# A change to a kernel

A Trainium2 kernel in raw Bass. Each change is traced through the code before it is run; then its result is given, and at the end why.

## The inputs

The reference program's inputs, by name, type and shape:

~~~text
x: float32 [16, 128, 128]
cond_1024: float32 [16, 128]
L0_cond_Wx: float32 [128, 512]
L0_cond_Wh: float32 [128, 512]
L0_cond_b: float32 [512]
L0_attn_W_theta: float32 [32, 128]
L0_attn_W_phi: float32 [32, 128]
L0_attn_W_g: float32 [128, 128]
L0_cond2_Wx: float32 [128, 512]
L0_cond2_Wh: float32 [128, 512]
L0_cond2_b: float32 [512]
L0_ffn_W1: float32 [128, 512]
L0_ffn_b1: float32 [512]
L0_ffn_W2: float32 [512, 128]
L0_ffn_b2: float32 [128]
~~~

## The kernel

This version passes the check below. Parts that the changes do not touch are left out, as marked.

~~~python
import math
from contextlib import ExitStack
import concourse.bass as bass
from concourse import mybir
def build(nc, x, cond, l1_wx, l1_wh, l1_b, w_theta, w_phi, w_g,
          l2_wx, l2_wh, l2_b, f_w1, f_b1, f_w2, f_b2, out):
    f32 = mybir.dt.float32
    bf16 = mybir.dt.bfloat16
    f16 = mybir.dt.float16
    ALU = mybir.AluOpType
    ACT = mybir.ActivationFunctionType
    NB, T, D = x.shape
    H = D
    LAT = w_theta.shape[0]
    P = 128
    CH = P // NB
    NCH = T // CH
    ITER = NCH // 2
    STEPS = 2 * CH
    NJ = f_w1.shape[1] // P
    WARM1 = [0, 0, 0, 0, 1, 3, 1, 3]
    WARM2 = [1, 1, 0, 1, 1, 1, 1, 1]
    GI, GF, GO, GG = range(4)
    GATES = [GF, GG, GI, GO]
    GINNER = [GG, GI]
    SC_OUT = 1.0 / math.sqrt(D)
    Z_UNIT = 2.0 ** 10
# ... lines 28 to 31 left out
    with ctx:
        def sb(name, shape, dt=f32):
            return ctx.enter_context(nc.sbuf_tensor(name, shape, dt))
# ... lines 35 to 39 left out
        xT = sb("xT", [P, NCH + 1, P])
# ... lines 41 to 44 left out
        ones = sb("ones", [P, P])
        wx = [sb(f"wx{n}", [P, 4 * H]) for n in (1, 2)]
        wh = [sb(f"wh{n}", [P, 4 * H]) for n in (1, 2)]
        bias = [sb(f"bias{n}", [P, 4 * H]) for n in (1, 2)]
# ... lines 49 to 54 stand in the diff
        w_inv = sb("w_inv", [P, 1])
        units = sb("units", [P, 2])
        exponent = sb("exponent", [P, 1], i32)
        scale = [sb(f"scale{n}", [P, 4]) for n in (1, 2)]
        unit_fill = [sb(f"unit_fill{n}", [P, NB]) for n in (1, 2)]
        ogate_h = sb("ogate_h", [P, NB])
        wh_parts = [sb(f"wh_parts{n}", [P, 2, 4 * H], f16) for n in (1, 2)]
        wh_rest = sb("wh_rest", [P, 4 * H])
        whf = [sb(f"whf{n}", [P, H]) for n in (1, 2)]
        wtp = sb("wtp", [P, 2, D])
        wg_rows = sb("wg_rows", [P, D])
        proj = sb("proj", [P, 2, D])
        w1 = sb("w1", [P, NJ * P])
# ... lines 68 to 70 left out
        fgate = sb("fgate", [P, NB])
        ogate = sb("ogate", [P, NB])
        scan = sb("scan", [P, 98])
        h_hi = sb("h_hi", [P, STEPS, NB], f16)
        h_lo = sb("h_lo", [P, STEPS, NB], f16)
# ... lines 76 to 79 left out
        ring = sb("ring", [P, STEPS, NB])
        hist = sb("hist", [P, NCH, P])
        rows = sb("rows", [P, 2, 2 * D])
        rows_t = sb("rows_t", [P, NB, 2 * D])
        rows0 = sb("rows0", [P, D])
        proj_at = sb("proj_at", [P, D])
        queries = sb("queries", [P, 2 * P])
        batch_of = sb("batch_of", [NB, P])
        same_batch = sb("same_batch", [P, 2 * P])
        scores = sb("scores", [P, 2 * P])
        p_batch = sb("p_batch", [P, NB, D])
        relu = sb("relu", [P, NJ, P])
        y_sb = sb("y_sb", [P, 2, D])
        gibank = [ps("gibank0"), ps("gibank1")]
        fobank = [ps("fobank0"), ps("fobank1")]
        cell = ps("cell")
        bankU, bankV, bankY = ps("bankU"), ps("bankV"), ps("bankY")
        c_scan, tanhc = cell[:, 0:3 * NB], cell[:, 3 * NB:4 * NB]
        c_psum = c_scan.rearrange("p (b k) -> p b k", k=3)[:, :, 2]
        scan_mul, scan_add = scan[:, 0:3 * NB], scan[:, 3 * NB + 1:6 * NB + 1]
        gi_slots = scan[:, 2:6 * NB + 2].rearrange("p (g b k) -> p g b k", g=2, k=3)[:, :, :, 0]
        fc_slots = scan_add.rearrange("p (b k) -> p b k", k=3)[:, :, 2]
        ident_ready = sem("ident_ready")
        weights2_loaded = sem("weights2_loaded")
        cond_loaded = sem("cond_loaded")
        rows_loaded = [sem("rows_loaded0"), sem("rows_loaded1")]
        x_transposed = sem("x_transposed")
        xT_kept = sem("xT_kept")
        cond_transposed = sem("cond_transposed")
        wtp_cleared = sem("wtp_cleared")
        bias1_cleared = sem("bias1_cleared")
        attn_w_loaded = sem("attn_w_loaded")
        proj_ready = sem("proj_ready")
        consts_ready = sem("consts_ready")
        scan_set = sem("scan_set")
        wx_ready = sem("wx_ready")
        wh_ready = sem("wh_ready")
        bias_ready = sem("bias_ready")
        wx1_loaded = sem("wx1_loaded")
        wh1_loaded = sem("wh1_loaded")
        bias1_loaded = sem("bias1_loaded")
        bias2_cleared = sem("bias2_cleared")
        set2_ready = sem("set2_ready")
        h0_kept = sem("h0_kept")
        rows_kept = sem("rows_kept")
        f_ready = [sem("f_ready1"), sem("f_ready2")]
        gi_ready = [sem("gi_ready1"), sem("gi_ready2")]
        o_ready = [sem("o_ready1"), sem("o_ready2")]
# ... lines 128 to 131 left out
        scale_made = [sem("scale_made1"), sem("scale_made2")]
        top_ready = [sem("top_ready1"), sem("top_ready2")]
        wh2_loaded = sem("wh2_loaded")
# ... lines 135 to 141 left out
        parts_ready = [sem("parts_ready1"), sem("parts_ready2")]
# ... lines 143 to 148 left out
        batch_ready = sem("batch_ready")
# ... lines 150 to 168 left out
        def gate_cols(g):
            return slice(g * H, (g + 1) * H)
# ... lines 171 to 173 left out
            return scale[layer][:, 0:1]
        def w_unit(layer):
            return scale[layer][:, 1:2]
        def h_back(layer):
# ... lines 178 to 198 stand in the diff
        def at(eng, value):
            return value if isinstance(value, int) else eng.snap(value)
# ... lines 201 to 209 stand in the diff
            def move_rows(c, slot):
                sp.wait_ge(rows_kept, c + 3)
                sp.dma_start(rows_t[c * CH:(c + 1) * CH, :, :], rows[:, slot, :]).then_inc(rows_moved[slot], 16)
            for c in range(NCH):
                if c < NCH - 1:
                    sp.wait_ge(x_transposed, c + 1)
                    sp.dma_start(x_rows[:, c % 2, :], x_ctb[min(c + 2, NCH - 1)]).then_inc(rows_loaded[c % 2], 16)
# ... lines 217 to 219 left out
            sp.sem_inc(y_stored[0], 16)
            sp.sem_inc(y_stored[1], 32)
            for slot in range(2):
                sp.sem_inc(xres_loaded[slot], 16)
                sp.sem_inc(xin_loaded[slot], 16)
            sp.wait_ge(x2_done, NB // 4)
            def bring(i, half):
                c = i * 2 + half
                sp.wait_ge(y_ready, c)
                sp.dma_start(xres[:, half:half + 1, :], x2T[:, bass.ds(c, 1), :]).then_inc(xres_loaded[half], 16)
                sp.wait_ge(x2_projected, c)
                sp.dma_start(xin[:, 1 - half:2 - half, :], x2T[:, bass.ds(c + 1, 1), :]
                             ).then_inc(xin_loaded[1 - half], 16)
            def store(c, slot, count):
                sp.wait_ge(y_copied, count + 1)
                sp.dma_start(out_tb[c], y_sb[:, slot, :]).then_inc(y_stored[slot], 16)
            sp.dma_start(xres[:, 1, :], x2T[:, 1, :]).then_inc(xres_loaded[1], 16)
            store(0, 0, 2)
            with sp.Fori(1, ITER) as i:
                bring(i, 0)
                c1 = sp.snap(i * 2 - 1)
                sp.wait_ge(y_copied, c1 + 3)
                sp.dma_start(out_tb[bass.ds(c1, 1)].rearrange("o t b d -> (o t) b d"), y_sb[:, 1, :]
                             ).then_inc(y_stored[1], 16)
                bring(i, 1)
                c2 = sp.snap(i * 2)
                sp.wait_ge(y_copied, c2 + 3)
                sp.dma_start(out_tb[bass.ds(c2, 1)].rearrange("o t b d -> (o t) b d"), y_sb[:, 0, :]
                             ).then_inc(y_stored[0], 16)
# ... lines 249 to 255 stand in the diff
            pool.wait_ge(ident_ready, 1)
            nc.gpsimd.affine_select(out=ident[:], in_=ident[:], compare_op=ALU.not_equal, fill=1.0, base=0,
                                    pattern=[[-1, P]], channel_multiplier=1).then_inc(ident_ready, 1)
            nc.gpsimd.memset(wtp[:], 0.0).then_inc(wtp_cleared, 1)
# ... lines 260 to 263 left out
            nc.gpsimd.memset(bias[1][:], 0.0).then_inc(bias2_cleared, 1)
            pool.wait_ge(bias2_cleared, 1)
            pool.dma_start(bias[1][0:1, :], l2_b.unsqueeze(0)).then_inc(weights2_loaded, 16)
            pool.dma_start(wx[1][:], l2_wx).then_inc(weights2_loaded, 16)
            pool.dma_start(wh[1][:], l2_wh).then_inc(wh2_loaded, 16)
            pool.dma_start(w1[:], f_w1).then_inc(weights2_loaded, 16)
            pool.dma_start(w2[:], f_w2.rearrange("(j p) d -> p j d", p=P)).then_inc(weights2_loaded, 16)
            pool.dma_start(b1[:], f_b1.rearrange("(j p) -> p j", p=P),
# ... lines 272 to 290 stand in the diff
        def _(pe):
            def gate_out(p, g):
                if g in (GF, GO):
                    c0 = P * (g == GO)
                    return fobank[p][:, c0:c0 + P]
                return gibank[p][:, 0:2 * P].rearrange("p (t g b) -> p t g b", g=2, b=NB)[:, :, GINNER.index(g), :]
            def step_out(p, t, g):
                if g in (GF, GO):
                    c0 = P * (g == GO) + NB * t
                    return fobank[p][:, c0:c0 + NB]
                c0 = (2 * t + GINNER.index(g)) * NB
                return gibank[p][:, c0:c0 + NB]
            def moving(tile, g):
                return tile if g in (GF, GO) else tile.rearrange("p (t b) -> p t b", b=NB)
            def bias_gate(layer, p, g):
                return nc.tensor.matmul(gate_out(p, g), bias[layer][:, gate_cols(g)],
                                        moving(ones[:, :], g),
                                        start=g in (GF, GG), stop=False, skip_group_check=True)
            def project_gate(layer, p, g, tile):
                return nc.tensor.matmul(gate_out(p, g), wx[layer][:, gate_cols(g)], moving(tile, g),
                                        start=False, stop=False, skip_group_check=True)
            def keep_warm(bank, n):
                for _ in range(n):
                    nc.tensor.matmul(bank[:, :], warm_w[:], warm_x[:], start=True, stop=True)
            def initial(layer, g):
                return nc.tensor.matmul(step_out(0, 0, g), wh[layer][:, gate_cols(g)], h0[:], start=False,
                                        stop=True, skip_group_check=True)
            def add_zeros(n):
# ... lines 319 to 328 stand in the diff
                        for part in range(2):
                            last = nc.tensor.matmul(step_out(p, t, g), wh_parts[layer][:, part, gate_cols(g)],
                                                    h[:, (s - 1) % STEPS, :],
                                                    start=False, stop=True, skip_group_check=True)
                    return last
                pe.wait_ge(h_ready[layer], count)
                nc.tensor.matmul(step_out(p, t, GF), whf[layer][:], ring[:, (s - 1) % STEPS, :],
                                 start=False, stop=True, skip_group_check=True).then_inc(f_ready[layer], 1)
                pe.wait_ge(hi_ready[layer], count)
                passes(h_hi, [GG, GI])
# ... lines 339 to 380 stand in the diff
            nc.tensor.transpose(bankY[:, P:2 * P], wg_rows[:], ident[:]).then_inc(proj_ready, 1)
            pe.wait_ge(ring_cleared, 2)
            def row_products(half, bank):
                nc.tensor.matmul(bank[:, 0:2 * D], ring[:, CH * half:CH * half + CH, :].rearrange("p t b -> p (t b)"),
                                 proj[:].rearrange("p a n -> p (a n)"), start=True, stop=True).then_inc(rows_ready, 1)
            def score_products(c0, keys, q0, n):
                return nc.tensor.matmul(bankY[:, 2 * P + c0:2 * P + c0 + n], keys, queries[:, q0:q0 + n],
                                        start=True, stop=True)
# ... lines 389 to 399 stand in the diff
                    for g in (GATES[0:1], GATES[1:])[t]:
                        bias_gate(0, 1 - p, g)
                if t == 2:
                    pe.wait_ge(xT_kept, i * 2 + (p + 2))
                    nc.tensor.matmul(bankU[:, 0:2 * P], proj_at[:], first_two, start=True, stop=True
                                     ).then_inc(queries_ready, 1)
                if t == 4:
                    pe.wait_ge(queries_kept, i * 2 + (p + 1))
                    pe.wait_ge(rows_kept, i * 2 + (p + 2))
                    score_products(0, ring[:, CH * (1 - p):CH * (2 - p), :].rearrange("p t b -> p (t b)"), 0, 2 * P
                                   ).then_inc(scores_ready, 1)
                if t in (2, 3):
                    rhs = xT[:, bass.ds(i * 2 + (p + 1), 1), :].rearrange("p c n -> p (c n)")
                    for g in (GATES[0:1], GATES[1:])[t - 2]:
                        project_gate(0, 1 - p, g, rhs)
# ... lines 415 to 431 stand in the diff
                    beside1(i, s)
            pe.wait_ge(set2_ready, SET2)
            for g in GATES:
                bias_gate(1, 0, g)
# ... lines 436 to 438 left out
            row_products(1, bankU)
            for g in GATES:
                initial(1, g)
            pe.wait_ge(scores_kept, NCH + 1)
            pe.wait_ge(rows_kept, NCH + 2)
            early_attention(rows[:, 0, D:2 * D], 0, 0, P).then_inc(early_attn_ready, 1)
            pe.wait_ge(x2_first, 1)
            project_gate(1, 0, GF, x2T[:, 0, :]).then_inc(f_ready[1], 1)
            project_gate(1, 0, GG, x2T[:, 0, :])
            project_gate(1, 0, GI, x2T[:, 0, :]).then_inc(gi_ready[1], 1)
            pe.wait_ge(f_done[1], 1)
            project_gate(1, 0, GO, x2T[:, 0, :]).then_inc(o_ready[1], 1)
            pe.sem_inc(x2_projected, 1)
            pe.wait_ge(parts_ready[1], PARTS[1])
            def outer_pair(q):
                if q >= 2:
                    pe.wait_ge(p_kept, q - 1)
                for k in range(2):
                    last = nc.tensor.matmul(OUTER_BANKS[q % len(OUTER_BANKS)][:, P * k:P * k + P],
                                            rows_t[:, 2 * q + k, 0:D], rows_t[:, 2 * q + k, D:2 * D],
                                            start=True, stop=True)
                last.then_inc(outer_ready, 1)
            hist_b = hist[:, 2:NCH, :].rearrange("p c (t b) -> p b (c t)", b=NB)
            LATE = T - STEPS
            def attend_quad(q):
# ... lines 464 to 466 left out
                elif q == 1:
                    pe.wait_ge(p_kept, NB // 2)
                for k in range(4):
                    last = nc.tensor.matmul((bankV, bankY)[q % 2][:, LATE * k:LATE * k + LATE],
                                            p_batch[:, 4 * q + k, :],
                                            hist_b[:, 4 * q + k, :], start=True, stop=True)
                last.then_inc(late_attn_ready, 1)
            def ffn_up(half, j, bank=bankU):
                return nc.tensor.matmul(bank[:, P * j:P * j + P],
                                        w1[:, j * P:j * P + P],
                                        ring[:, CH * half:CH * half + CH, :].rearrange("p t b -> p (t b)"),
                                        start=True, stop=True)
            def ffn_down(j):
                return nc.tensor.matmul(bankY[:, 0:D], relu[:, j, :], w2[:, j, :], start=False, stop=(j == NJ - 1))
            def residual(x2):
                return nc.tensor.matmul(bankY[:, 0:D], x2, ident[:], start=True, stop=False)
            for s in range(STEPS):
                if s > 0:
                    step(1, s, s, filler=0)
                if s == 0:
                    nc.tensor.matmul(bankU[:, 0:D], hist[:, 0, :], proj[:, 1, :], start=True, stop=True
# ... lines 488 to 490 left out
                if s == 1:
                    for g in GATES:
                        bias_gate(1, 1, g)
                if s == 2:
# ... lines 495 to 498 left out
                    keep_warm(bankU, 1)
# ... lines 500 to 507 left out
                if s in (4, 5, 6, 7):
                    last = project_gate(1, 1, GATES[s - 4], x2T[:, 1, :])
                if s == 7:
                    last.then_inc(x2_projected, 1)
                if s in (7, 8, 9, 10):
                    attend_quad(s - 7)
                if s in (8, 9, 10, 11):
                    bias_gate(1, 0, GATES[s - 8])
                if s == 11:
                    for j in range(NJ):
                        last = ffn_up(0, j)
                    last.then_inc(hidden_ready, 2)
                if s == 12:
                    pe.wait_ge(x2_done, NB // 4)
                    residual(x2T[:, 0, :])
                    for g in GATES:
                        last = project_gate(1, 0, g, x2T[:, 2, :])
                    last.then_inc(x2_projected, 1)
# ... lines 526 to 533 left out
                if s >= 13:
                    keep_warm(bankV, 1 + 2 * (s == 15))
            with pe.Fori(1, ITER) as i:
                for s in range(STEPS):
                    p, t = s // CH, s % CH
                    step(1, s, i * STEPS + s)
# ... lines 540 to 543 left out
                    if t == 1:
                        for j in range(2, 4):
                            last = ffn_up(1 - p, j)
                        last.then_inc(hidden_ready, 1)
# ... lines 548 to 561 left out
                    if t in (2, 3, 6, 7):
                        g = {2: GF, 3: GG, 6: GI, 7: GO}[t]
                        bias_gate(1, 1 - p, g)
                        last = project_gate(1, 1 - p, g, xin[:, 1 - p, :])
                    if t == 7:
                        last.then_inc(x2_projected, 1)
                    keep_warm(bankV, WARM2[t])
# ... lines 569 to 574 left out
            for j in range(NJ):
# ... lines 576 to 579 left out
                last = ffn_down(j)
            last.then_inc(y_ready, 1)
        @block.scalar
        def _(act):
            act.dma_start(wh[0][:], l1_wh).then_inc(wh1_loaded, 16)
            act.dma_start(wx[0][:], l1_wx).then_inc(wx1_loaded, 16)
            act.wait_ge(ident_ready, 2)
            nc.scalar.activation(warm[:], ident[:, 0:1], ACT.Sigmoid)
# ... lines 588 to 608 stand in the diff
                                     ACT.Tanh, scale=0.5 / Z_UNIT).then_inc(scan_inputs[layer], 1)
                act.wait_ge(o_ready[layer], n1)
                nc.scalar.activation(ogate[:], fobank[p][:, P + NB * t:P + NB * t + NB],
                                     ACT.Sigmoid, scale=1.0 / Z_UNIT).then_inc(o_done[layer], 1)
                act.wait_ge(c_ready[layer], n1)
                nc.scalar.activation(tanhc, c_psum, ACT.Tanh,
                                     scale=0.5).then_inc(h_inputs[layer], 1)
            def keep_rows(slot, i, c, bank=bankY):
                act.wait_ge(rows_moved[slot], i * 16 + 16)
                act.wait_ge(rows_ready, c + 1)
                nc.scalar.copy(rows[:, slot, :], bank[:, 0:2 * D]).then_inc(rows_kept, 1)
            def beside1(i, s):
                p, t = s // CH, s % CH
                if t == 1:
                    c = at(act, i * 2 + (p + 1))
                    act.wait_ge(x_transposed, i * 2 + (p + 2))
                    nc.scalar.mul(xT[:, bass.ds(c, 1), :].rearrange("p c n -> p (c n)"),
                                  bankU[:, 0:P], Z_UNIT).then_inc(xT_kept, 1)
                if t == 2:
                    keep_rows(p, i, i * 2 + p)
                if t == 3:
# ... lines 630 to 639 stand in the diff
                    beside1(i, s)
            keep_rows(0, ITER, NCH, bankU)
            for s in range(STEPS):
                step(1, s, s)
                if s == 0:
                    act.wait_ge(rows0_ready, 1)
                    nc.scalar.copy(rows0[:], bankU[:, 0:D]).then_inc(rows0_kept, 1)
# ... lines 647 to 651 left out
            with act.Fori(1, ITER) as i:
                for s in range(STEPS):
                    step(1, s, i * STEPS + s)
            for j in (1, 3):
                act.wait_ge(hidden_ready, NCH + 1 + j)
                nc.scalar.activation(relu[:, j, :], UP_BANKS[j][:, P * j:P * j + P], ACT.Relu,
# ... lines 658 to 666 stand in the diff
            nc.vector.memset(hist[:, 0:2, :], 0.0).then_inc(ring_cleared, 1)
            nc.vector.memset(units[:, 0:1], 0.5 * W_LOW * 2.0 ** 5).then_inc(units_set, 1)
            nc.vector.memset(units[:, 1:2], 0.5 * W_LOW * 2.0 ** -5).then_inc(units_set, 1)
            nc.vector.memset(exponent[:], EXPONENT).then_inc(units_set, 1)
            dve.wait_ge(ident_ready, 2)
            nc.vector.tensor_copy(batch_of[:].rearrange("p (t b) -> p t b", b=NB),
                                  ident[0:NB, 0:NB].unsqueeze(1).broadcast_to([NB, CH, NB])).then_inc(batch_ready, 1)
            nc.vector.memset(scan[:], 1.0).then_inc(scan_set, 1)
# ... lines 675 to 727 stand in the diff
                                        op=ALU.mult).then_inc(scan_inputs[layer], 1)
                dve.wait_ge(scan_inputs[layer], n * 2 + 2)
                nc.vector.tensor_tensor_scan(out=c_scan, data0=scan_mul, data1=scan_add, initial=0.0,
                                             op0=ALU.mult, op1=ALU.add).then_inc(c_ready[layer], 1)
# ... lines 732 to 737 stand in the diff
                nc.vector.tensor_tensor(out=h_hi[:, s, :], in0=tanhc, in1=ogate_h[:],
                                        op=ALU.mult).then_inc(hi_ready[layer], 1)
# ... lines 740 to 745 stand in the diff
            def early_x2(c):
                dve.wait_ge(early_attn_ready, c + 1)
                nc.vector.scalar_tensor_tensor(out=x2T[:, c, :], in0=xT[:, c, :], scalar=1.0 / Z_UNIT,
                                               in1=bankV[:, P * c:P * c + P], op0=ALU.mult, op1=ALU.add
                                               ).then_inc(x2_first, 1)
            def beside1(i, s):
                p, t = s // CH, s % CH
                if t == 5:
                    dve.wait_ge(scores_ready, i * 2 + (p + 1))
                    keep_scores(2 * P)
                if t == CH - 1:
                    c = at(dve, i * 2 + p)
# ... lines 758 to 772 stand in the diff
                    beside1(i, s)
            dve.wait_ge(scores_ready, NCH + 1)
            keep_scores(P)
# ... lines 776 to 782 stand in the diff
                                               in0=late(xT)[:, 4 * q:4 * q + 4], scalar=1.0 / Z_UNIT,
                                               in1=(bankV, bankY)[q % 2][:, 0:4 * (T - STEPS)].rearrange(
                                                   "p (b c t) -> p b c t", b=4, t=CH),
                                               op0=ALU.mult, op1=ALU.add).then_inc(x2_done, 1)
            def late(tile):
                return tile[:, 2:NCH, :].rearrange("p c (t b) -> p b c t", b=NB)
            dve.sem_inc(y_copied, 2)
            dve.sem_inc(relu_done, 4)
            def relu_block(j, bank=bankU):
                nc.vector.tensor_scalar(relu[:, j, :], bank[:, P * j:P * j + P],
                                        b1[:, j:j + 1], 0.0, ALU.add, ALU.max).then_inc(relu_done, 1)
            for s in range(STEPS):
                step(1, s, s)
# ... lines 796 to 809 left out
                if s == 15:
                    dve.wait_ge(y_stored[0], 16)
                    dve.wait_ge(y_ready, 2)
                    nc.vector.tensor_tensor(out=y_sb[:, 0, :], in0=bankY[:, 0:D], in1=b2[:],
                                            op=ALU.add).then_inc(y_copied, 1)
            with dve.Fori(1, ITER) as i:
                for s in range(STEPS):
                    p, t = s // CH, s % CH
                    step(1, s, i * STEPS + s)
# ... lines 819 to 826 left out
                    if t == 6:
                        dve.wait_ge(y_stored[1 - p], i * 16 + 16)
                        dve.wait_ge(y_ready, c + 1)
                        nc.vector.tensor_tensor(out=y_sb[:, 1 - p, :], in0=bankY[:, 0:D], in1=b2[:],
# ... lines 831 to 836 left out
            nc.vector.tensor_tensor(out=y_sb[:, 1, :], in0=bankY[:, 0:D], in1=b2[:], op=ALU.add).then_inc(y_copied, 1)
# ... lines 838 to 855 left out
~~~

## The check

Each version is built for the chip and then run in the instruction-level simulator with its race detector on. The run must end, and the outputs must be finite and agree with the reference within bounds. A version can fail by a data race, a semaphore race, a deadlock, NaN or inf, wrong values, a read of memory that it has not written, or a refusal by the build. The simulator fills memory that was never written with NaN and refuses most reads of bytes that still belong to an earlier tile.

## Change 1, to the kernel above

~~~diff
--- before.py
+++ after.py
@@ -49,6 +49,7 @@
         cond_rows = sb("cond_rows", [NB, H])
         h0 = sb("h0", [P, NB])
         w_most = [sb(f"w_most{n}", [P, 1]) for n in (1, 2)]
+        w_halves = sb("w_halves", [P, 2])
         w_diag = sb("w_diag", [P, P])
         w_top = sb("w_top", [P, 1])
         w_pow = sb("w_pow", [P, 1])
@@ -178,21 +179,15 @@
             return scale[layer][:, 2:3]
         def pair_back(layer):
             return scale[layer][:, 3:4]
-        def split_wh(eng, e, layer):
-            done, w, parts = parts_ready[layer], wh[layer], wh_parts[layer]
-            e.tensor_scalar(whf[layer][:], w[:, gate_cols(GF)], w_unit(layer), None, ALU.mult).then_inc(done, 1)
-            e.tensor_scalar(parts[:, 0, :], w[:], w_unit(layer), None, ALU.mult).then_inc(done, 1)
-            if layer == 0:
-                eng.wait_ge(done, 2)
-                e.scalar_tensor_tensor(out=parts[:, 1, :], in0=w[:], scalar=w_unit(layer), in1=parts[:, 0, :],
-                                       op0=ALU.mult, op1=ALU.subtract).then_inc(done, 1)
-            else:
-                e.tensor_scalar(wh_rest[:], w[:], w_unit(layer), None, ALU.mult).then_inc(done, 1)
-                eng.wait_ge(done, 3)
-                e.tensor_tensor(out=parts[:, 1, :], in0=wh_rest[:], in1=parts[:, 0, :],
-                                op=ALU.subtract).then_inc(done, 1)
-        PARTS = [3, 4]
+        def part(layer, which, g):
+            return wh_parts[layer][:, which, gate_cols(g)]
+        def rest_of_first(g):
+            nc.vector.scalar_tensor_tensor(out=part(0, 1, g), in0=wh[0][:, gate_cols(g)], scalar=w_unit(0),
+                                           in1=part(0, 0, g), op0=ALU.mult, op1=ALU.subtract
+                                           ).then_inc(parts_ready[0], 1)
+        PARTS = [2 + 3, 3 + 2]
         SCALED = 10
+        SET2 = 1 + 2 + 1 + 1 + 1
         def clear_c(layer):
             nc.vector.memset(c_psum, 0.0).then_inc(c_cleared, 1)
             nc.vector.wait_ge(c_cleared, layer + 1)
@@ -201,9 +196,9 @@
         @block.sync
         def _(sp):
             sp.dma_start(x_rows[:, 0, :], x_ctb[0]).then_inc(rows_loaded[0], 16)
+            sp.dma_start(cond_rows[:], cond).then_inc(cond_loaded, 16)
             sp.wait_ge(bias1_cleared, 1)
             sp.dma_start(bias[0][0:1, :], l1_b.unsqueeze(0)).then_inc(bias1_loaded, 16)
-            sp.dma_start(cond_rows[:], cond).then_inc(cond_loaded, 16)
             sp.dma_start(x_rows[:, 1, :], x_ctb[1]).then_inc(rows_loaded[1], 16)
             sp.sem_inc(rows_moved[0], 32)
             sp.sem_inc(rows_moved[1], 16)
@@ -249,7 +244,6 @@
             store(NCH - 1, 1, NCH + 1)
             for slot in range(2):
                 sp.wait_ge(y_stored[slot], 16 * (NCH // 2 + 1 + slot))
-        SET2 = 1 + 2 + 1 + 1 + 1
         @block.gpsimd
         def _(pool):
             nc.gpsimd.memset(ident[:], 0.0).then_inc(ident_ready, 1)
@@ -272,19 +266,6 @@
                            allow_slow_non_contiguous=True).then_inc(weights2_loaded, 16)
             pool.dma_start(b2[:], f_b2.unsqueeze(0).broadcast_to([P, D])).then_inc(weights2_loaded, 16)
             nc.gpsimd.memset(x2T[:, NCH, :], 0.0).then_inc(set2_ready, 1)
-            pool.wait_ge(weights2_loaded, 96)
-            nc.gpsimd.tensor_scalar(wx[1][:, 0:3 * H], wx[1][:, 0:3 * H], Z_UNIT, None, ALU.mult).then_inc(set2_ready, 1)
-            nc.gpsimd.tensor_scalar(wx[1][:, gate_cols(GG)], wx[1][:, gate_cols(GG)], 2.0 * Z_UNIT, None,
-                                    ALU.mult).then_inc(set2_ready, 1)
-            nc.gpsimd.tensor_scalar(bias[1][:, gate_cols(GG)], bias[1][:, gate_cols(GG)], 2.0, None,
-                                    ALU.mult).then_inc(set2_ready, 1)
-            pool.wait_ge(scale_made[1], 1)
-            nc.gpsimd.tensor_scalar(wh[1][:, gate_cols(GG)], wh[1][:, gate_cols(GG)], 2.0, None,
-                                    ALU.mult).then_inc(set2_ready, 1)
-            pool.wait_ge(scale_made[1], SCALED)
-            nc.gpsimd.tensor_scalar(w1[:], w1[:], h_back(1), None, ALU.mult).then_inc(set2_ready, 1)
-            pool.wait_ge(set2_ready, SET2)
-            split_wh(pool, nc.gpsimd, 1)
         OUTER_BANKS = [bankU, bankY]
         UP_BANKS = [bankU, cell, gibank[0], fobank[0]]
         @block.tensor
@@ -319,10 +300,10 @@
                 for _ in range(n):
                     nc.tensor.matmul(bankV[:, :], zeros[:, 0:P], warm_x[:], start=False, stop=True,
                                      skip_group_check=True)
-            def top_product(layer, out):
-                pe.wait_ge(scale_made[layer], 2)
+            def top_product(layer, out, made=2):
+                pe.wait_ge(scale_made[layer], made)
                 nc.tensor.matmul(out, ones[:], w_diag[:], start=True, stop=True).then_inc(top_ready[layer], 1)
-            def step(layer, s, count, filler=1):
+            def step(layer, s, count, filler=1, o_parts=None):
                 p, t = s // CH, s % CH
                 def passes(h, gs):
                     for g in gs:
@@ -339,42 +320,46 @@
                 pe.wait_ge(lo_ready[layer], count)
                 passes(h_lo, [GG, GI]).then_inc(gi_ready[layer], 1)
                 add_zeros(filler)
+                if o_parts:
+                    pe.wait_ge(parts_ready[layer], o_parts)
                 pe.wait_ge(f_done[layer], count + 1)
                 passes(h_hi, [GO])
                 passes(h_lo, [GO]).then_inc(o_ready[layer], 1)
             first_two = hist[:, 0:2, :].rearrange("p c n -> p (c n)")
             pe.wait_ge(consts_ready, 1)
-            keep_warm(bankV, 4)
-            pe.wait_ge(consts_ready, 2)
+            keep_warm(bankV, 6)
             pe.wait_ge(ident_ready, 2)
             pe.wait_ge(rows_loaded[0], 16)
             nc.tensor.transpose(bankU[:, 0:P], x_rows[:, 0, :], ident[:]).then_inc(x_transposed, 1)
-            pe.wait_ge(batch_ready, 1)
-            nc.tensor.matmul(bankY[:, P:2 * P], batch_of[:], batch_of[:], start=True, stop=True)
-            keep_warm(bankV, 1)
             pe.wait_ge(cond_loaded, 16)
             nc.tensor.transpose(bankY[:, 0:NB], cond_rows[:], ident[0:NB, 0:NB]).then_inc(cond_transposed, 1)
-            keep_warm(bankV, 2)
+            pe.wait_ge(batch_ready, 1)
+            nc.tensor.matmul(fobank[1][:, 0:P], batch_of[:], batch_of[:], start=True, stop=True
+                             ).then_inc(cond_transposed, 1)
+            pe.wait_ge(consts_ready, 2)
+            pe.wait_ge(bias1_loaded, 16)
+            bias_gate(0, 0, GF)
+            pe.wait_ge(wh1_loaded, 16)
+            pe.wait_ge(h0_kept, 1)
+            initial(0, GF)
+            pe.wait_ge(bias_ready, 1)
+            bias_gate(0, 0, GG)
+            top_product(0, gibank[1][:, 0:P])
+            pe.wait_ge(xT_kept, 1)
+            pe.wait_ge(wx1_loaded, 16)
+            project_gate(0, 0, GF, xT[:, 0, :]).then_inc(f_ready[0], 1)
+            bias_gate(0, 0, GI)
+            initial(0, GI)
+            project_gate(0, 0, GI, xT[:, 0, :])
+            pe.wait_ge(wh_ready, 1)
+            initial(0, GG)
+            pe.wait_ge(wx_ready, 1)
+            project_gate(0, 0, GG, xT[:, 0, :]).then_inc(gi_ready[0], 1)
             nc.tensor.matmul(bankV[:, :], zeros[:, 0:P], warm_x[:], start=True, stop=True, skip_group_check=True)
-            pe.wait_ge(bias_ready, 1)
-            for g in GATES[0:3]:
-                bias_gate(0, 0, g)
-                if g == GF:
-                    pe.wait_ge(xT_kept, 1)
-                    pe.wait_ge(wx_ready, 1)
-                project_gate(0, 0, g, xT[:, 0, :])
-                if g == GF:
-                    pe.wait_ge(h0_kept, 1)
-                    pe.wait_ge(wh_ready, 1)
-                last = initial(0, g)
-                if g == GF:
-                    last.then_inc(f_ready[0], 1)
-                    top_product(0, gibank[1][:, 0:P])
-            last.then_inc(gi_ready[0], 1)
             pe.wait_ge(f_done[0], 1)
             bias_gate(0, 0, GO)
-            project_gate(0, 0, GO, xT[:, 0, :])
-            initial(0, GO).then_inc(o_ready[0], 1)
+            initial(0, GO)
+            project_gate(0, 0, GO, xT[:, 0, :]).then_inc(o_ready[0], 1)
             pe.wait_ge(attn_w_loaded, 48)
             nc.tensor.matmul(bankY[:, 0:P], wtp[:, 1, :], wtp[:, 0, :], start=True, stop=True)
             nc.tensor.matmul(bankY[:, 2 * P:3 * P], wtp[:, 0, :], wtp[:, 1, :], start=True, stop=True)
@@ -389,11 +374,15 @@
             def early_attention(values, c0, q0, n):
                 return nc.tensor.matmul(bankV[:, q0:q0 + n], values, scores[:, c0:c0 + n],
                                         start=False, stop=True, skip_group_check=True)
-            def beside1(i, s):
+            def beside1(i, s, first=False):
                 p, t = s // CH, s % CH
                 if t == 0:
                     pe.wait_ge(rows_loaded[1 - p], i * 16 + 16 * (p + 1))
                     nc.tensor.transpose(bankU[:, 0:P], x_rows[:, 1 - p, :], ident[:]).then_inc(x_transposed, 1)
+                if s == 2 and first:
+                    pe.wait_ge(rows_kept, 1)
+                    row_products(1, bankY)
+                if t == 0 and not (first and s == 0):
                     pe.wait_ge(rows_kept, i * 2 + (p + 1))
                     row_products(1 - p, bankY)
                 if t in (0, 1):
@@ -415,17 +404,17 @@
                 if t == 6:
                     pe.wait_ge(scores_kept, i * 2 + (p + 1))
                     early_attention(rows[:, p, D:2 * D], 0, 0, 2 * P)
+                if s == 5 and first:
+                    pe.wait_ge(scale_made[1], 5)
                 keep_warm(bankU, WARM1[t])
             for s in range(STEPS):
+                if s == 1:
+                    pe.wait_ge(parts_ready[0], 4)
                 if s > 0:
-                    if s == 1:
-                        pe.wait_ge(parts_ready[0], PARTS[0])
-                    step(0, s, s)
-                if s == 13:
-                    pe.wait_ge(scale_made[1], 3)
-                beside1(0, s)
-                if s == 12:
-                    top_product(1, bankU[:, 2 * P:3 * P])
+                    step(0, s, s, o_parts=PARTS[0] if s == 1 else None)
+                beside1(0, s, first=True)
+                if s == 4:
+                    top_product(1, bankU[:, 2 * P:3 * P], 4)
             with pe.Fori(1, ITER) as i:
                 for s in range(STEPS):
                     step(0, s, i * STEPS + s)
@@ -588,21 +577,50 @@
             act.wait_ge(x_transposed, 1)
             nc.scalar.mul(xT[:, 0, :], bankU[:, 0:P], Z_UNIT).then_inc(xT_kept, 1)
             act.wait_ge(cond_transposed, 1)
-            nc.scalar.mul(h0[:], bankY[:, 0:NB], Z_UNIT)
+            nc.scalar.mul(h0[:], bankY[:, 0:NB], Z_UNIT).then_inc(h0_kept, 1)
+            act.wait_ge(cond_transposed, 2)
             nc.scalar.copy(same_batch[:].rearrange("p (c n) -> p c n", c=2),
-                           bankY[:, P:2 * P].unsqueeze(1).broadcast_to([P, 2, P])).then_inc(h0_kept, 1)
-            def keep_proj():
-                act.wait_ge(proj_ready, 1)
-                act.wait_ge(scale_made[0], SCALED)
-                nc.scalar.mul(proj[:, 0, :], bankY[:, 0:P], pair_back(0))
-                nc.scalar.mul(proj_at[:], bankY[:, 2 * P:3 * P], pair_back(0))
-                nc.scalar.mul(proj[:, 1, :], bankY[:, P:2 * P], h_back(0)).then_inc(rows_kept, 1)
-            def step(layer, s, n):
+                           fobank[1][:, 0:P].unsqueeze(1).broadcast_to([P, 2, P]))
+            def high_parts(layer):
+                nc.scalar.mul(wh_parts[layer][:, 0, :], wh[layer][:], w_unit(layer)).then_inc(parts_ready[layer], 1)
+            def keep_proj(k):
+                if k == 0:
+                    act.wait_ge(proj_ready, 1)
+                    act.wait_ge(scale_made[0], SCALED)
+                    nc.scalar.mul(proj[:, 0, :], bankY[:, 0:P], pair_back(0))
+                    nc.scalar.mul(proj[:, 1, :], bankY[:, P:2 * P], h_back(0))
+                else:
+                    nc.scalar.mul(proj_at[:], bankY[:, 2 * P:3 * P], pair_back(0)).then_inc(rows_kept, 1)
+            def set_layer2(s):
+                if s == 4:
+                    act.wait_ge(weights2_loaded, 96)
+                    nc.scalar.mul(wx[1][:, 0:3 * H], wx[1][:, 0:3 * H], Z_UNIT).then_inc(set2_ready, 1)
+                if s == 5:
+                    nc.scalar.mul(wx[1][:, gate_cols(GG)], wx[1][:, gate_cols(GG)], 2.0 * Z_UNIT).then_inc(set2_ready, 1)
+                    nc.scalar.mul(bias[1][:, gate_cols(GG)], bias[1][:, gate_cols(GG)], 2.0).then_inc(set2_ready, 1)
+                if s == 6:
+                    act.wait_ge(scale_made[1], 2)
+                    nc.scalar.mul(wh[1][:, gate_cols(GG)], wh[1][:, gate_cols(GG)], 2.0).then_inc(set2_ready, 1)
+                if s == 12:
+                    act.wait_ge(scale_made[1], SCALED + 2)
+                    act.wait_ge(set2_ready, SET2 - 1)
+                    high_parts(1)
+                if s == 13:
+                    nc.scalar.mul(wh_rest[:], wh[1][:], w_unit(1)).then_inc(parts_ready[1], 1)
+                if s == 14:
+                    nc.scalar.mul(whf[1][:], wh[1][:, gate_cols(GF)], w_unit(1)).then_inc(parts_ready[1], 1)
+                if s == 15:
+                    nc.scalar.mul(w1[:], w1[:], h_back(1)).then_inc(set2_ready, 1)
+            def step(layer, s, n, first=False):
                 p, t = s // CH, s % CH
                 n1 = n + 1
                 act.wait_ge(f_ready[layer], n1)
                 nc.scalar.activation(fgate[:], fobank[p][:, NB * t:NB * t + NB],
                                      ACT.Sigmoid, scale=1.0 / Z_UNIT).then_inc(f_done[layer], 1)
+                if first:
+                    act.wait_ge(wh_ready, 1)
+                    act.wait_ge(scale_made[0], SCALED - 2)
+                    high_parts(0)
                 act.wait_ge(gi_ready[layer], n1)
                 nc.scalar.activation(gi_slots,
                                      gibank[p][:, 2 * NB * t:2 * NB * (t + 1)].rearrange("p (g b) -> p g b", g=2),
@@ -630,10 +648,11 @@
                     act.wait_ge(queries_ready, i * 2 + (p + 1))
                     nc.scalar.copy(queries[:], bankU[:, 0:2 * P]).then_inc(queries_kept, 1)
             for s in range(STEPS):
-                step(0, s, s)
-                if s == 0:
-                    keep_proj()
+                step(0, s, s, first=s == 0)
                 beside1(0, s)
+                if s < 2:
+                    keep_proj(s)
+                set_layer2(s)
             with act.Fori(1, ITER) as i:
                 for s in range(STEPS):
                     step(0, s, i * STEPS + s)
@@ -658,9 +677,9 @@
                                      bias=b1[:, j:j + 1]).then_inc(relu_act_done, 1)
         @block.vector
         def _(dve):
-            nc.vector.memset(bias[0][:], 0.0).then_inc(bias1_cleared, 1)
             nc.vector.memset(warm_w[:], 1.0)
             nc.vector.memset(warm_x[:], 1.0).then_inc(consts_ready, 1)
+            nc.vector.memset(bias[0][:], 0.0).then_inc(bias1_cleared, 1)
             nc.vector.memset(ones[:], Z_UNIT)
             nc.vector.memset(zeros[:], 0.0).then_inc(consts_ready, 1)
             nc.vector.memset(ring[:, CH:STEPS, :], 0.0).then_inc(ring_cleared, 1)
@@ -675,53 +694,63 @@
             dve.wait_ge(scan_set, 1)
             nc.vector.memset(scan_mul.rearrange("p (b k) -> p b k", k=3)[:, :, 0], 0.0).then_inc(scan_set, 1)
             clear_c(0)
-            def most_of(layer, loaded):
+            def most_of(out, cols, layer, loaded):
                 dve.wait_ge(loaded, 16)
-                nc.vector.tensor_reduce(w_most[layer][:], wh[layer][:], axis=mybir.AxisListType.X, op=ALU.max,
+                nc.vector.tensor_reduce(out, wh[layer][:, cols], axis=mybir.AxisListType.X, op=ALU.max,
                                         apply_absolute_value=True).then_inc(scale_made[layer], 1)
-            def spread_most(layer):
-                dve.wait_ge(scale_made[layer], 1)
+            def spread_most(layer, made):
+                dve.wait_ge(scale_made[layer], made)
                 nc.vector.tensor_scalar(w_diag[:], ident[:], w_most[layer][:], 1.0 / Z_UNIT, ALU.mult,
                                         ALU.mult).then_inc(scale_made[layer], 1)
-            def scale_from(layer, top):
+            def top_of(layer, top):
                 dve.wait_ge(top_ready[layer], 1)
                 nc.vector.tensor_reduce(w_top[:], top, axis=mybir.AxisListType.X, op=ALU.max
                                         ).then_inc(scale_made[layer], 1)
-                dve.wait_ge(scale_made[layer], 3)
+            def power_of(layer, made):
+                dve.wait_ge(scale_made[layer], made)
                 nc.vector.tensor_tensor(out=w_pow[:].bitcast(i32), in0=w_top[:].bitcast(i32), in1=exponent[:],
                                         op=ALU.bitwise_and).then_inc(scale_made[layer], 1)
-                dve.wait_ge(scale_made[layer], 4)
+                dve.wait_ge(scale_made[layer], made + 1)
                 nc.vector.tensor_scalar(w_pow[:], w_pow[:], W_LOW, W_HIGH, ALU.max, ALU.min
                                         ).then_inc(scale_made[layer], 1)
-                dve.wait_ge(scale_made[layer], 5)
+            def inverse_of(layer, made):
+                dve.wait_ge(scale_made[layer], made)
                 nc.vector.tensor_tensor(out=w_inv[:].bitcast(i32), in0=w_pow[:].bitcast(i32), in1=exponent[:],
                                         op=ALU.bitwise_xor).then_inc(scale_made[layer], 1)
+            def units_of(layer, made):
                 nc.vector.tensor_scalar(scale[layer][:, 0:1], w_pow[:], 2.0 ** 5 / W_LOW, None,
                                         ALU.mult).then_inc(scale_made[layer], 1)
-                dve.wait_ge(scale_made[layer], 7)
+                dve.wait_ge(scale_made[layer], made + 1)
                 nc.vector.tensor_scalar(scale[layer][:, 1:3], units[:], w_inv[:], None,
                                         ALU.mult).then_inc(scale_made[layer], 1)
+            def fills_of(layer, made):
+                dve.wait_ge(scale_made[layer], made)
                 nc.vector.tensor_scalar(unit_fill[layer][:], ones[:, 0:NB], h_unit(layer), 1.0 / Z_UNIT,
                                         ALU.mult, ALU.mult).then_inc(scale_made[layer], 1)
-                dve.wait_ge(scale_made[layer], SCALED - 1)
                 nc.vector.tensor_scalar(scale[layer][:, 3:4], h_back(layer), h_back(layer), SC_OUT,
                                         ALU.mult, ALU.mult).then_inc(scale_made[layer], 1)
             dve.wait_ge(units_set, 3)
             dve.wait_ge(bias1_loaded, 16)
             nc.vector.tensor_scalar(bias[0][:, gate_cols(GG)], bias[0][:, gate_cols(GG)], 2.0, None,
                                     ALU.mult).then_inc(bias_ready, 1)
-            most_of(0, wh1_loaded)
-            spread_most(0)
+            most_of(w_most[0][:], slice(0, 4 * H), 0, wh1_loaded)
+            spread_most(0, 1)
             nc.vector.tensor_scalar(wh[0][:, gate_cols(GG)], wh[0][:, gate_cols(GG)], 2.0, None,
                                     ALU.mult).then_inc(wh_ready, 1)
             dve.wait_ge(wx1_loaded, 16)
             nc.vector.tensor_scalar(wx[0][:, gate_cols(GG)], wx[0][:, gate_cols(GG)], 2.0, None,
                                     ALU.mult).then_inc(wx_ready, 1)
-            scale_from(0, gibank[1][:, 0:P])
-            dve.wait_ge(scale_made[0], SCALED)
+            top_of(0, gibank[1][:, 0:P])
+            power_of(0, 3)
+            inverse_of(0, 5)
+            units_of(0, 6)
+            fills_of(0, 8)
+            nc.vector.tensor_scalar(whf[0][:], wh[0][:, gate_cols(GF)], w_unit(0), None,
+                                    ALU.mult).then_inc(parts_ready[0], 1)
+            dve.wait_ge(parts_ready[0], 2)
             dve.wait_ge(wh_ready, 1)
-            split_wh(dve, nc.vector, 0)
-            def step(layer, s, n):
+            rest_of_first(GG)
+            def step(layer, s, n, first=False):
                 n1 = n + 1
                 dve.wait_ge(f_done[layer], n1)
                 nc.vector.tensor_tensor(out=fc_slots, in0=fgate[:], in1=c_psum,
@@ -732,6 +761,8 @@
                 dve.wait_ge(o_done[layer], n1)
                 nc.vector.tensor_tensor(out=ogate_h[:], in0=ogate[:], in1=unit_fill[layer][:],
                                         op=ALU.mult).then_inc(h_inputs[layer], 1)
+                if first:
+                    rest_of_first(GI)
                 dve.wait_ge(h_inputs[layer], n * 2 + 2)
                 nc.vector.tensor_tensor(out=ring[:, s, :], in0=tanhc, in1=ogate_h[:],
                                         op=ALU.mult).then_inc(h_ready[layer], 1)
@@ -740,6 +771,8 @@
                 dve.wait_ge(hi_ready[layer], n1)
                 nc.vector.tensor_tensor(out=h_lo[:, s, :], in0=ring[:, s, :], in1=h_hi[:, s, :],
                                         op=ALU.subtract).then_inc(lo_ready[layer], 1)
+                if first:
+                    rest_of_first(GO)
             def keep_scores(n):
                 nc.vector.tensor_tensor(out=scores[:, 0:n], in0=bankY[:, 2 * P:2 * P + n], in1=same_batch[:, 0:n],
                                         op=ALU.mult).then_inc(scores_kept, 1)
@@ -758,15 +791,36 @@
                     nc.vector.tensor_copy(hist[:, bass.ds(c, 1), :].rearrange("p c n -> p (c n)"),
                                           ring[:, CH * p:CH * p + CH, :].rearrange("p t b -> p (t b)")
                                           ).then_inc(hist_done, 1)
+            def rest_of_second(cols):
+                dve.wait_ge(parts_ready[1], 2)
+                nc.vector.tensor_tensor(out=wh_parts[1][:, 1, cols], in0=wh_rest[:, cols], in1=wh_parts[1][:, 0, cols],
+                                        op=ALU.subtract).then_inc(parts_ready[1], 1)
             for s in range(STEPS):
-                step(0, s, s)
+                step(0, s, s, first=s == 0)
                 beside1(0, s)
+                if s == 1:
+                    most_of(w_halves[:, 0:1], slice(0, 2 * H), 1, wh2_loaded)
+                if s == 2:
+                    most_of(w_halves[:, 1:2], slice(2 * H, 4 * H), 1, wh2_loaded)
+                if s == 3:
+                    dve.wait_ge(scale_made[1], 2)
+                    nc.vector.tensor_reduce(w_most[1][:], w_halves[:], axis=mybir.AxisListType.X, op=ALU.max
+                                            ).then_inc(scale_made[1], 1)
+                    spread_most(1, 3)
+                if s == 4:
+                    top_of(1, bankU[:, 2 * P:3 * P])
+                if s == 6:
+                    power_of(1, 5)
+                if s == 7:
+                    inverse_of(1, 7)
                 if s == 8:
-                    most_of(1, wh2_loaded)
+                    units_of(1, 8)
                 if s == 9:
-                    spread_most(1)
-                if s == 12:
-                    scale_from(1, bankU[:, 2 * P:3 * P])
+                    fills_of(1, 10)
+                if s == 14:
+                    rest_of_second(slice(0, H))
+                if s == 15:
+                    rest_of_second(slice(2 * H, 4 * H))
             with dve.Fori(1, ITER) as i:
                 for s in range(STEPS):
                     step(0, s, i * STEPS + s)
@@ -776,7 +830,7 @@
             dve.wait_ge(lo_ready[0], T)
             clear_c(1)
             early_x2(0)
-            dve.wait_ge(set2_ready, SET2)
+            dve.wait_ge(scale_made[1], SCALED + 2)
             def late_x2(q):
                 dve.wait_ge(late_attn_ready, q + 1)
                 nc.vector.scalar_tensor_tensor(out=late(x2T)[:, 4 * q:4 * q + 4],
~~~

### Trace

1. Inventory, in diff order.
 - `w_halves` [P,2] is a new 8-byte-per-partition tile.
 - `split_wh` becomes `part` and `rest_of_first`. PARTS becomes [5,5]; SET2 = 6 moves up.
 - SP issues the `cond_rows` load before the bias load.
 - Pool loses the layer 2 scaling and its `weights2_loaded` wait.
 - PE: the prologue is reordered, `batch_of` goes to fobank[1], `row_products(1)` moves to s=2, and the layer 2 top product moves to s=4 in bankU.
 - ACT: `high_parts`, a split `keep_proj`, and `set_layer2` on parts_ready, set2_ready and rows_kept.
 - DVE: the scale chain is split and spread over s=1..9, and the rest parts are made at s=0, 14 and 15.

2. Layer 1 parts. Increments on parts_ready[0] are `whf[0]` (DVE), `high_parts(0)` (ACT), then GG, GI and GO (DVE): 5 = PARTS[0]. DVE waits for 2 before GG; only whf and high can supply those. PE waits for 4 before step 1. Could 4 be reached without GI? GO follows GI on DVE's in-order queue and GG follows high, so 4 means whf, high, GG and GI. GO is taken behind `o_parts` = 5. GF's low part is never made, and the printed `passes` calls name only GG, GI and GO.

3. Does that wait close a cycle? GI's part follows `dve.wait_ge(o_done[layer], n1)` at n=0, which needs o_ready from PE's prologue. PE issues that before step 1, and beside1 at s=0 no longer waits on rows_kept. ACT's `high_parts(0)` follows f_done and waits for wh_ready and scale_made[0] ≥ 8. DVE reaches 8 after `top_of`, which needs PE's top product; PE issues that before f_ready. The chain has one direction.

4. scale_made[0] counts: most 1, spread 2, top 3, and 4, clamp 5, inverse 6, h unit 7, cols 1:3 8, fill 9, pair 10. `w_unit` is column 1, so ACT's 8 covers it. DVE dropped `dve.wait_ge(scale_made[0], SCALED)`. Is `unit_fill[0]` then stale in step 0? The DVE drain alone does not make a read after a write safe, as the Trainium skill's Vector page warns. However, `dve.wait_ge(parts_ready[0], 2)` needs the increment of `whf[0]`, which is behind the fill on a strict FIFO queue, so the fill has finished.

5. Prologue accumulation. `bias_gate(0,0,GF)` starts fobank[0]; initial and project add to it. GG starts gibank[0] before GI's bias, initial and project; GG's own initial and project follow. GO starts nothing and overwrites columns whose bits GF's start cleared, then accumulates. By the Trainium skill's PSUM page a start clears the whole bank's bits, so the order of starts matters; no second start falls inside either open group.

6. Early reads on PE. GF and GI columns of wh and wx are read behind `wh1_loaded` and `wx1_loaded`, while DVE doubles only GG columns [3H,4H). GG products wait for wh_ready and wx_ready. bias GF waits for bias1_loaded, and SP issued that load after bias1_cleared. `ones` precedes `zeros` on DVE, covered by consts_ready 2. `h0` has h0_kept. The six early warm products use only `warm_w` and `warm_x`.

7. fobank[1] holds the batch product; ACT copies it after cond_transposed 2, without an increment. Can PE's `bias_gate(0,1,GF)` at s=0 collide with that read? PE passed `pe.wait_ge(f_done[0], 1)`, raised by a later ACT instruction on a FIFO engine. The same increment orders DVE's later read of `same_batch`. gibank[1] is next written at s=1, after parts_ready 4, by which time DVE's top reduction is over. ACT's bankY read of cond precedes h0_kept, which PE awaits before its next bankY write.

8. rows_kept 1 now comes from `keep_proj(1)` at ACT s=1. bankY holds the three projections until then. PE's next bankY write is `row_products(1, bankY)` at s=2, behind `pe.wait_ge(rows_kept, 1)`. That wait also covers `proj_at` for the query product. ACT's keep_rows at s=2 gets rows_ready 1, giving rows_kept 2; s=4 waits for 2, and s=8 waits for 2 before `row_products(0)`. ring's second half is still zero at s=2, so the early product keeps its meaning.

9. Layer 2 scale: halves 1 and 2, joined 3, spread 4, top 5, and 6, clamp 7, inverse 8, units 9 and 10, fills 11 and 12 = SCALED+2. The passed arguments 3, 5, 7, 8 and 10 match; `units_of` waits for 9 before reading w_inv. PE's top product waits for 4, made at DVE s=3, so PE can get there after its own step 4.

10. Is bankU overwritten while DVE reduces it? Before s=4's product, queries_kept has already closed ACT's read of bankU, and that beside1's warm product precedes it on PE. The next bankU write is `keep_warm(bankU, 3)` at s=5, directly after `pe.wait_ge(scale_made[1], 5)`. Step 5 itself writes other banks. DVE makes 5 at s=4, needing only step 4, so no deadlock arises either.

11. ACT's layer 2 work. weights2_loaded gets six increments of 16, which is 96. set2_ready gets one from Pool, two for wx, one for bias, one for wh GG and one for w1: 6. At s=12 the wait for 5 excludes only w1, which ACT issues later, so the doubled wh GG has landed. Doubling itself waits for scale_made[1] ≥ 2, after both half reductions. scale_made 12 arrives at DVE s=9.

12. parts_ready[1]: high (s=12), wh_rest (13), whf (14) and two DVE subtractions = 5. The wait for 2 at s=14 can be met only by ACT's first two, since DVE's own come after it. At s=15 that ordering is already established. Slices [0,H) and [2H,4H) cover GI, GO and GG. ACT at s=13 needs nothing from DVE s=14.

13. Removed wait: DVE had `set2_ready` before `late_x2`, which also ordered `b1` and `b2`. Now ACT's weights2_loaded wait at s=4 precedes later f_done increments that DVE awaits, so those loads remain ordered. PE still waits for set2_ready 6 before layer 2 and parts_ready[1] 5 before its steps.

14. Operands: ACT multiplies with a [P,1] scale, SBUF or PSUM in, SBUF out; no f16 write goes to PSUM. Both rest forms existed before on legal SBUF operands. The power-of-two units keep the scaling exact either way. `w_halves` has both columns written before its reduce.

15. Weighing: no fault was met. The riskiest new access is DVE's reduction of bankU[:, 2P:3P] beside PE's whole-bank warm products, closed by the wait for scale_made[1] 5 at s=5. Next is the overlapped parts hand-off, closed by 4 and 5. The remaining risk is in lines left out; the forecast is a pass.

Verdict before the run: it passes the check (chance of passing: 86 in 100).

### Result

The version passed the check.

## Why change 1 passed

A near version failed with a data race:

~~~text
PsumBankConflict: PSUM bank conflict (core 0): Activation READ(bankY) and the earlier PE WRITE(bankY) both use PSUM bank 7, partitions 0-31, and nothing orders them: the earlier instruction is PE instruction #9 and engine Activation is only synchronized with PE instructions through #8.
Prior Instruction I-227 :  PE Matmult wait:S[batch_ready]>=1 out=[dt.float32@bankY_set+384:[[512, 128], [1, 128]]] in=[dt.float32@batch_of_set:[[128, 16], [1, 128]], dt.float32@batch_of_set:[[128, 16], [1, 128]]] start_tensor_calc=True stop_tensor_calc=True tile_size=(32, 128) tile_position=(0, 0)  update:S[cond_transposed]++1
[cut]
~~~

From that version to this one:

~~~diff
--- before.py
+++ after.py
@@ -335,5 +335,5 @@
             nc.tensor.transpose(bankY[:, 0:NB], cond_rows[:], ident[0:NB, 0:NB]).then_inc(cond_transposed, 1)
             pe.wait_ge(batch_ready, 1)
-            nc.tensor.matmul(bankY[:, 3 * P:4 * P], batch_of[:], batch_of[:], start=True, stop=True
+            nc.tensor.matmul(fobank[1][:, 0:P], batch_of[:], batch_of[:], start=True, stop=True
                              ).then_inc(cond_transposed, 1)
             pe.wait_ge(consts_ready, 2)
@@ -581,5 +581,5 @@
             act.wait_ge(cond_transposed, 2)
             nc.scalar.copy(same_batch[:].rearrange("p (c n) -> p c n", c=2),
-                           bankY[:, 3 * P:4 * P].unsqueeze(1).broadcast_to([P, 2, P]))
+                           fobank[1][:, 0:P].unsqueeze(1).broadcast_to([P, 2, P]))
             def high_parts(layer):
                 nc.scalar.mul(wh_parts[layer][:, 0, :], wh[layer][:], w_unit(layer)).then_inc(parts_ready[layer], 1)
~~~

The easiest place to break was the ACT read of `bankY[:, 0:NB]` into `h0`. The reordered prologue issues the `batch_of` product after the `cond_rows` transpose, each raising `cond_transposed`. ACT makes `h0` after `act.wait_ge(cond_transposed, 1)`, which covers only the transpose. The product may still be running beside that read.

What keeps this right is the output `fobank[1][:, 0:P]`: a different bank. ACT reads it only after `act.wait_ge(cond_transposed, 2)`, and PE's next bankY write stands behind `pe.wait_ge(h0_kept, 1)`.

The near version put the product in `bankY[:, 3 * P:4 * P]`. Its columns are disjoint from `0:NB`, but the bank is the same. The message names that pair: Activation READ(bankY) against PE instruction #9, I-227, writing at bankY_set+384, with Activation synchronized only through #8. The read is the `h0` multiply: it is the only ACT read of bankY between the waits for 1 and 2, and the copy into `same_batch` waits for 2.

The deciding rule is in the message and in the Trainium skill's PSUM page: unordered accesses of two engines to one bank and quadrant collide, whatever the columns. In the kernel before the change both matmuls shared bankY, but the product was issued before the transpose, whose `cond_transposed` increment covered both.

On a chip. No chip run of this version is shown, and a pass in the simulator leaves that open.

The trace in hindsight. The forecast was right. Step 7 decided it: it placed the batch product in fobank[1], closed its read with cond_transposed 2 and the later f_done, and found that PE's next bankY write stands behind h0_kept. It did not spell out that ACT's wait for 1 leaves the product concurrent with the `h0` read; the separate bank makes that harmless. Step 1 puts the rest parts at s=0, 14 and 15, but layer 1's GG part is made by `rest_of_first(GG)` before DVE's loop. Recounted: scale_made[0] ends at 10 and scale_made[1] at 12; set2_ready reaches 6, parts_ready 5 and 5, and weights2_loaded 96. The pass settles, for the simulator, the overlapped parts hand-off of steps 2 to 4 and the bankU reduction of step 10. Step 2 speaks of "the printed `passes` calls", and its definition is printed as well, partly in the diff and partly in the kernel.

To carry over. When a reordered prologue moves a matmul after the one whose increment another engine awaits, check that the moved matmul's output bank differs from the bank that engine then reads, or that the two accesses are ordered. Disjoint columns of one bank are not enough.
